# Message-walk vector operands moved into PSUM: the node-position row and the per-group edge weights

A Trainium2 kernel in raw Bass, reviewed for correctness before it was run.

## The reference

~~~python
import numpy as np
import jax
import jax.numpy as jnp
def _softmax(x, axis=-1):
    return jax.nn.softmax(x, axis=axis)
def _gelu(x):
    return jax.nn.gelu(x, approximate=True)
def _silu(x):
    return jax.nn.silu(x)
def _sigmoid(x):
    return jax.nn.sigmoid(x)
def _layernorm(x, axis=-1, eps=1e-05):
    m = jnp.mean(x, axis=axis, keepdims=True)
    v = jnp.var(x, axis=axis, keepdims=True)
    return (x - m) / jnp.sqrt(v + eps)
def _scatter_add(tgt, idx, src, axis=0):
    return tgt.at[idx].add(src)
def _segment_sum(src, seg, n):
    return jax.ops.segment_sum(src, seg, n)
kernel_name = 'mk_gps_d1_gnn_r8_bff0fb'
def setup_inputs(seed: int=0):
    np.random.seed(seed)
    _w = jnp.asarray
    def _rec_inputs():
        import jax
        import jax.numpy as jnp
        _gk = jax.random.key(seed)
        x = -0.0001126 + 1 * jax.random.normal(jax.random.fold_in(_gk, 1), (6250, 256), jnp.float32)
        src = jax.random.randint(jax.random.fold_in(_gk, 2), (200000,), 0, 6250, jnp.int32)
        dst = jax.random.randint(jax.random.fold_in(_gk, 3), (200000,), 0, 6250, jnp.int32)
        _o = jnp.argsort(dst, stable=True)
        src = src[_o]
        dst = dst[_o]
        return (x, src, dst)
    x, src, dst = _rec_inputs()
    def _L0_gnn_setup():
        import jax, jax.numpy as jnp
        import numpy as np
        N, IN_CH, HID, HEADS, OUT_CH, E = (3750, 256, 128, 4, 256, 60000)
        NEG_SLOPE = 0.2
        def gat_conv(x, W, a_src, a_dst, bias, src, dst, heads, out_ch, concat):
            n = x.shape[0]
            h = (x @ W).reshape(n, heads, out_ch)
            al_s = jnp.einsum('nhc,hc->nh', h, a_src)
            al_d = jnp.einsum('nhc,hc->nh', h, a_dst)
            logits = jax.nn.leaky_relu(al_s[src] + al_d[dst], NEG_SLOPE)
            m = jax.lax.stop_gradient(jax.ops.segment_max(logits, dst, num_segments=n))
            e = jnp.exp(logits - m[dst])
            denom = jax.ops.segment_sum(e, dst, num_segments=n)
            alpha = e / denom[dst]
            msg = h[src] * alpha[:, :, None]
            out = jax.ops.segment_sum(msg, dst, num_segments=n)
            out = out.reshape(n, heads * out_ch) if concat else out.mean(axis=1)
            return out + bias
        key = jax.random.key(seed)
        ks = jax.random.split(key, 12)
        s = lambda fin: 1.0 / np.sqrt(fin)
        return {'x': jax.random.normal(ks[0], (N, IN_CH), jnp.float32), 'edge_index': jax.random.randint(ks[1], (2, E), 0, N, jnp.int32), 'W1': jax.random.normal(ks[2], (IN_CH, HEADS * HID), jnp.float32) * s(IN_CH), 'a_src1': jax.random.normal(ks[3], (HEADS, HID), jnp.float32) * s(HID), 'a_dst1': jax.random.normal(ks[4], (HEADS, HID), jnp.float32) * s(HID), 'b1': jnp.zeros((HEADS * HID,), jnp.float32), 'prelu_w': jnp.asarray(0.25, jnp.float32), 'W2': jax.random.normal(ks[5], (HEADS * HID, OUT_CH), jnp.float32) * s(HEADS * HID), 'a_src2': jax.random.normal(ks[6], (1, OUT_CH), jnp.float32) * s(OUT_CH), 'a_dst2': jax.random.normal(ks[7], (1, OUT_CH), jnp.float32) * s(OUT_CH), 'b2': jnp.zeros((OUT_CH,), jnp.float32)}
    _L0_gnn_all = _L0_gnn_setup()
    _L0_gnn_in = {k: v for k, v in _L0_gnn_all.items() if k in ('W1', 'a_src1', 'a_dst1', 'b1', 'prelu_w', 'W2', 'a_src2', 'a_dst2', 'b2')}
    del _L0_gnn_all
    def _L0_mix_setup():
        import jax, jax.numpy as jnp
        import numpy as np
        import math
        EMBED = 256
        HEADS = 4
        HEAD_DIM = EMBED // HEADS
        OUT_DIM = 256
        LN_EPS = 1e-05
        def _qkv_init(key):
            spread = math.sqrt(3.0 / EMBED)
            gain, delta = (0.01, 0.01)
            w = jax.random.uniform(key, (EMBED, EMBED), minval=-spread, maxval=spread) * gain
            return w + delta * jnp.eye(EMBED, dtype=w.dtype)
        def _layer_norm(x, g, b):
            mu = jnp.mean(x, axis=-1, keepdims=True)
            var = jnp.mean(jnp.square(x - mu), axis=-1, keepdims=True)
            return (x - mu) * jax.lax.rsqrt(var + LN_EPS) * g + b
        def _split_heads(x, B, S):
            return x.reshape(B, S, HEADS, HEAD_DIM).transpose(0, 2, 1, 3)
        key = jax.random.key(seed)
        ks = jax.random.split(key, 6)
        seq = jax.random.normal(ks[0], (4, 1024, EMBED), dtype=jnp.float32)
        wq = _qkv_init(ks[1])
        wk = _qkv_init(ks[2])
        wv = _qkv_init(ks[3])
        bound = 1.0 / math.sqrt(EMBED)
        wo = jax.random.uniform(ks[4], (OUT_DIM, EMBED), minval=-bound, maxval=bound)
        bo = jax.random.uniform(ks[5], (OUT_DIM,), minval=-bound, maxval=bound)
        ln_k_g = jnp.ones((HEAD_DIM,), jnp.float32)
        ln_k_b = jnp.zeros((HEAD_DIM,), jnp.float32)
        ln_v_g = jnp.ones((HEAD_DIM,), jnp.float32)
        ln_v_b = jnp.zeros((HEAD_DIM,), jnp.float32)
        return {'seq': seq, 'wq': wq, 'wk': wk, 'wv': wv, 'wo': wo, 'bo': bo, 'ln_k_g': ln_k_g, 'ln_k_b': ln_k_b, 'ln_v_g': ln_v_g, 'ln_v_b': ln_v_b}
    _L0_mix_all = _L0_mix_setup()
    _L0_mix_in = {k: v for k, v in _L0_mix_all.items() if k in ('wq', 'wk', 'wv', 'wo', 'bo', 'ln_k_g', 'ln_k_b', 'ln_v_g', 'ln_v_b')}
    del _L0_mix_all
    def _L0_ffn_setup():
        import jax, jax.numpy as jnp
        import numpy as np
        TOP_K = 2
        key = jax.random.key(seed)
        ks = jax.random.split(key, 4)
        B, L, D, H, E = (8, 512, 256, 1024, 8)
        s = 0.02
        return {'x': jax.random.normal(ks[0], (B, L, D), jnp.float32), 'Wg': jax.random.normal(ks[1], (D, E), jnp.float32) * s, 'bg': jnp.zeros((E,), jnp.float32), 'W1': jax.random.normal(ks[2], (E, D, H), jnp.float32) * s, 'b1': jnp.zeros((E, H), jnp.float32), 'W2': jax.random.normal(ks[3], (E, H, D), jnp.float32) * s, 'b2': jnp.zeros((E, D), jnp.float32)}
    _L0_ffn_all = _L0_ffn_setup()
    _L0_ffn_in = {k: v for k, v in _L0_ffn_all.items() if k in ('Wg', 'bg', 'W1', 'b1', 'W2', 'b2')}
    del _L0_ffn_all
    return {'x': x, 'src': src, 'dst': dst, 'L0_gnn_W1': _L0_gnn_in['W1'], 'L0_gnn_a_src1': _L0_gnn_in['a_src1'], 'L0_gnn_a_dst1': _L0_gnn_in['a_dst1'], 'L0_gnn_b1': _L0_gnn_in['b1'], 'L0_gnn_prelu_w': _L0_gnn_in['prelu_w'], 'L0_gnn_W2': _L0_gnn_in['W2'], 'L0_gnn_a_src2': _L0_gnn_in['a_src2'], 'L0_gnn_a_dst2': _L0_gnn_in['a_dst2'], 'L0_gnn_b2': _L0_gnn_in['b2'], 'L0_mix_wq': _L0_mix_in['wq'], 'L0_mix_wk': _L0_mix_in['wk'], 'L0_mix_wv': _L0_mix_in['wv'], 'L0_mix_wo': _L0_mix_in['wo'], 'L0_mix_bo': _L0_mix_in['bo'], 'L0_mix_ln_k_g': _L0_mix_in['ln_k_g'], 'L0_mix_ln_k_b': _L0_mix_in['ln_k_b'], 'L0_mix_ln_v_g': _L0_mix_in['ln_v_g'], 'L0_mix_ln_v_b': _L0_mix_in['ln_v_b'], 'L0_ffn_Wg': _L0_ffn_in['Wg'], 'L0_ffn_bg': _L0_ffn_in['bg'], 'L0_ffn_W1': _L0_ffn_in['W1'], 'L0_ffn_b1': _L0_ffn_in['b1'], 'L0_ffn_W2': _L0_ffn_in['W2'], 'L0_ffn_b2': _L0_ffn_in['b2']}
def reference(x, src, dst, L0_gnn_W1, L0_gnn_a_src1, L0_gnn_a_dst1, L0_gnn_b1, L0_gnn_prelu_w, L0_gnn_W2, L0_gnn_a_src2, L0_gnn_a_dst2, L0_gnn_b2, L0_mix_wq, L0_mix_wk, L0_mix_wv, L0_mix_wo, L0_mix_bo, L0_mix_ln_k_g, L0_mix_ln_k_b, L0_mix_ln_v_g, L0_mix_ln_v_b, L0_ffn_Wg, L0_ffn_bg, L0_ffn_W1, L0_ffn_b1, L0_ffn_W2, L0_ffn_b2):
    import jax
    import jax.numpy as jnp
    def _L0_gnn_ref(x, edge_index, W1, a_src1, a_dst1, b1, prelu_w, W2, a_src2, a_dst2, b2):
        import jax, jax.numpy as jnp
        import numpy as np
        N, IN_CH, HID, HEADS, OUT_CH, E = (3750, 256, 128, 4, 256, 60000)
        NEG_SLOPE = 0.2
        def gat_conv(x, W, a_src, a_dst, bias, src, dst, heads, out_ch, concat):
            n = x.shape[0]
            h = (x @ W).reshape(n, heads, out_ch)
            al_s = jnp.einsum('nhc,hc->nh', h, a_src)
            al_d = jnp.einsum('nhc,hc->nh', h, a_dst)
            logits = jax.nn.leaky_relu(al_s[src] + al_d[dst], NEG_SLOPE)
            m = jax.lax.stop_gradient(jax.ops.segment_max(logits, dst, num_segments=n))
            e = jnp.exp(logits - m[dst])
            denom = jax.ops.segment_sum(e, dst, num_segments=n)
            alpha = e / denom[dst]
            msg = h[src] * alpha[:, :, None]
            out = jax.ops.segment_sum(msg, dst, num_segments=n)
            out = out.reshape(n, heads * out_ch) if concat else out.mean(axis=1)
            return out + bias
        n = x.shape[0]
        loop = jnp.arange(n, dtype=edge_index.dtype)
        src = jnp.concatenate([edge_index[0], loop])
        dst = jnp.concatenate([edge_index[1], loop])
        h = gat_conv(x, W1, a_src1, a_dst1, b1, src, dst, HEADS, HID, concat=True)
        h = jnp.where(h >= 0, h, prelu_w * h)
        z = gat_conv(h, W2, a_src2, a_dst2, b2, src, dst, 1, OUT_CH, concat=False)
        return z
    def _L0_mix_ref(seq, wq, wk, wv, wo, bo, ln_k_g, ln_k_b, ln_v_g, ln_v_b):
        import jax, jax.numpy as jnp
        import numpy as np
        import math
        EMBED = 256
        HEADS = 4
        HEAD_DIM = EMBED // HEADS
        OUT_DIM = 256
        LN_EPS = 1e-05
        def _qkv_init(key):
            spread = math.sqrt(3.0 / EMBED)
            gain, delta = (0.01, 0.01)
            w = jax.random.uniform(key, (EMBED, EMBED), minval=-spread, maxval=spread) * gain
            return w + delta * jnp.eye(EMBED, dtype=w.dtype)
        def _layer_norm(x, g, b):
            mu = jnp.mean(x, axis=-1, keepdims=True)
            var = jnp.mean(jnp.square(x - mu), axis=-1, keepdims=True)
            return (x - mu) * jax.lax.rsqrt(var + LN_EPS) * g + b
        def _split_heads(x, B, S):
            return x.reshape(B, S, HEADS, HEAD_DIM).transpose(0, 2, 1, 3)
        B, S, _ = seq.shape
        q = _split_heads(seq @ wq.T, B, S)
        k = _split_heads(seq @ wk.T, B, S)
        v = _split_heads(seq @ wv.T, B, S)
        k = _layer_norm(k, ln_k_g, ln_k_b)
        v = _layer_norm(v, ln_v_g, ln_v_b)
        kv = jnp.einsum('bhsd,bhse->bhde', k, v) / S
        ga = jnp.einsum('bhsd,bhde->bhse', q, kv)
        ga = ga.transpose(0, 2, 1, 3).reshape(B, S, EMBED)
        return ga @ wo.T + bo
    def _L0_ffn_ref(x, Wg, bg, W1, b1, W2, b2):
        import jax, jax.numpy as jnp
        import numpy as np
        TOP_K = 2
        B, L, D = x.shape
        E = W1.shape[0]
        xf = x.reshape(-1, D)
        gate_logits = xf @ Wg + bg
        top_w, top_i = jax.lax.top_k(gate_logits, TOP_K)
        top_w = jax.nn.softmax(top_w, axis=-1)
        w_dense = jnp.sum(jax.nn.one_hot(top_i, E, dtype=xf.dtype) * top_w[..., None], axis=1)
        out = jnp.zeros_like(xf)
        for e in range(E):
            h = jax.nn.gelu(xf @ W1[e] + b1[e], approximate=False)
            out = out + w_dense[:, e:e + 1] * (h @ W2[e] + b2[e])
        return out.reshape(B, L, D)
    edge_index = jnp.stack([src, dst])
    xn = _layernorm(x, axis=-1)
    x = x + _L0_gnn_ref(xn, edge_index, L0_gnn_W1, L0_gnn_a_src1, L0_gnn_a_dst1, L0_gnn_b1, L0_gnn_prelu_w, L0_gnn_W2, L0_gnn_a_src2, L0_gnn_a_dst2, L0_gnn_b2) + _L0_mix_ref(xn[None], L0_mix_wq, L0_mix_wk, L0_mix_wv, L0_mix_wo, L0_mix_bo, L0_mix_ln_k_g, L0_mix_ln_k_b, L0_mix_ln_v_g, L0_mix_ln_v_b)[0]
    x = x + _L0_ffn_ref(_layernorm(x, axis=-1)[None], L0_ffn_Wg, L0_ffn_bg, L0_ffn_W1, L0_ffn_b1, L0_ffn_W2, L0_ffn_b2)[0]
    return x
_drawn_inputs = setup_inputs
def setup_inputs(seed=0):
    import zlib
    import numpy as np
    out = dict(_drawn_inputs(seed))
    spreads = {'L0_gnn_b1': (0.0, 0.1),
     'L0_gnn_b2': (0.0, 0.1),
     'L0_mix_ln_k_g': (1.0, 0.6),
     'L0_mix_ln_k_b': (0.0, 0.8),
     'L0_mix_ln_v_g': (1.0, 0.6),
     'L0_mix_ln_v_b': (0.0, 0.8),
     'L0_ffn_bg': (0.0, 0.283),
     'L0_ffn_b1': (0.0, 0.308),
     'L0_ffn_b2': (0.0, 0.1)}
    factors = {'L0_gnn_a_dst1': 24.208,
     'L0_gnn_a_src2': 21.594,
     'L0_gnn_a_dst2': 64.0,
     'L0_mix_wq': 6.863,
     'L0_mix_wk': 7.263,
     'L0_mix_wv': 7.437,
     'L0_mix_wo': 6.791,
     'L0_mix_bo': 3.206}
    for name, (base, spread) in spreads.items():
        noise = np.random.default_rng([zlib.crc32(name.encode()), seed]).standard_normal(out[name].shape)
        drawn = base * np.exp(spread * noise) if base else spread * noise
        out[name] = jnp.asarray(drawn.astype(out[name].dtype))
    for name, factor in factors.items():
        out[name] = (out[name] * factor).astype(out[name].dtype)
    return out
~~~

## The kernel before

This version passed the check below.

Parts that the change does not touch are left out, as marked.

~~~python
from contextlib import ExitStack
import concourse.bass as bass
from concourse import mybir
ALU = mybir.AluOpType
ACT = mybir.ActivationFunctionType
F32 = mybir.dt.float32
I32 = mybir.dt.int32
BF16 = mybir.dt.bfloat16
AX_X = mybir.AxisListType.X
P = 128
N = 6250
D = 256
DK = D // P
NT = -(-N // P)
NP = NT * P
LAST = N - (NT - 1) * P
U = 7
TRIPS = NT // U
UPARTS = ((0, 4), (4, U))
assert TRIPS * U == NT
EDGES = 200000
TPS = 2
BLOCK_BITS = (P * TPS).bit_length() - 1
BLOCKS = -(-EDGES // (P * TPS))
C = BLOCKS * TPS
EP = C * P
HEADS1 = 4
F1 = 512
MIX_HEADS = 8
HD = 64
EPS = 1e-5
SLOPE = 0.2
BIG = 1e30
W = P
NW = NP // W
STEPS = BLOCKS + NW - 1
SJ = -(-STEPS // P)
SP = SJ * P
G = 2
RING = 6
SETS = 3
AHEAD = 2
ROW_TILES = -(-C // P)
GATHERS = 4
LANDINGS = 4
CHUNK = 4
FAR = 2.0 ** 100
OUT_OF_RANGE = 1 << 20
NEXP = 8
HID = 1024
TT = (2 * N + NEXP * (P - 1)) // P
SLOTS = TT * P
class Memory:
# ... lines 54 to 59 left out
    def sb(self, name, shape, dt=F32):
        return self.ctx.enter_context(self.nc.sbuf_tensor(f"{self.stage}_{name}", shape, dt))
    def ps(self, name, shape, dt=F32):
        return self.ctx.enter_context(self.nc.psum_tensor(f"{self.stage}_{name}", shape, dt))
    def swdge_sem(self, name):
        self.sems.append(self.program.enter_context(self.nc.semaphore(f"{self.stage}_{name}")))
        return self.sems[-1]
    def sem(self, name, starts=0):
        self.sems.append(self.ctx.enter_context(self.nc.semaphore(f"{self.stage}_{name}")))
# ... lines 69 to 86 left out
def constants(nc, k):
    with nc.Block() as block:
        @block.gpsimd
        def _(pool):
# ... lines 91 to 97 left out
            nc.gpsimd.tensor_copy(k["node"][:, :], k["node_i"][:, :])
            nc.gpsimd.tensor_copy(k["count"][:, :], k["count_i"][:, :])
def node_pass(nc, k, d):
    with ExitStack() as ctx:
# ... lines 102 to 134 left out
        mix = m.sb("mix", [P, DK, D])
        pT = m.ps("pT", [P, 2, 512])
        pH = m.ps("pH", [P, 2, F1])
        pKV = m.ps("pKV", [P, 2, F1])
        pA = m.ps("pA", [P, 512])
        pS = m.ps("pS", [P, 4, P])
        first_i = m.sb("first_i", [1, C], I32)
        first_f = m.sb("first_f", [1, C])
# ... lines 143 to 148 left out
        XPARTS = [(c, min(c + 10, NT)) for c in range(0, NT, 10)]
# ... lines 150 to 179 left out
        WLOADS = 14
# ... lines 181 to 444 left out
def edge_pass(nc, k, d):
    with ExitStack() as ctx:
# ... lines 447 to 471 left out
        dst_f = m.sb("dst_f", [P, SJ, TPS * P])
        pT = m.ps("pT", [P, 2, 4, P])
        pR = m.ps("pR", [P, 512])
        pO = m.ps("pO", [P, 512])
        tiles_ready = m.sem("tiles_ready")
        runs_in = m.swdge_sem("runs_in")
# ... lines 478 to 489 left out
        QUADS = SJ * TPS // 2
# ... lines 491 to 594 left out
def attention_pass(nc, k, d, layer, H, attn):
    with ExitStack() as ctx:
        m = Memory(nc, ctx, f"attn{layer}")
        LOOKED = ROW_TILES if H == 1 else 2 * CHUNK
        GROUPS = (C - LOOKED * P) // GATHERS if LOOKED < ROW_TILES else 0
        assert not GROUPS or LOOKED * P + GROUPS * GATHERS == C and P % LANDINGS == 0
        CHUNKS = [range(t, min(t + CHUNK, LOOKED)) for t in range(0, LOOKED, CHUNK)]
        NQ = len(CHUNKS)
# ... lines 603 to 634 left out
        carried = m.sb("carried", [P, 2 * H])
        pPlace = m.ps("pPlace", [P, 2, 512])
        pTile = m.ps("pTile", [P, 2, 512])
        pTerm = m.ps("pTerm", [P, 2, CHUNK // 2, 512])
        pF, pE, pK = pPlace[:, 0, :], pPlace[:, 1, :], pTile[:, 0, :]
        by_place = target[:, :, :].rearrange("p c h -> p (c h)")[:, 0:P * LOOKED * H].rearrange("p (r j h) -> p r j h", r=P, h=H)
        terms_stored = m.sem("terms_stored")
# ... lines 642 to 674 left out
        SCANS = [(H, True), (2 * H, False), (H, False)]
# ... lines 676 to 687 left out
        with nc.Block() as block:
# ... lines 689 to 777 left out
            def _(pe):
# ... lines 779 to 819 left out
                for r, (n, _) in enumerate(SCANS):
# ... lines 821 to 823 left out
                    pe.wait_ge(carry_scanned, r + 1)
                    nc.tensor.transpose(pK[:, 0:n], row_scan[0:n, 0:P], k["ident"][0:n, 0:n]).then_inc(carry_back, 1)
            @block.vector
            def _(dve):
# ... lines 828 to 892 left out
                def run_scan(r, of, to):
# ... lines 894 to 909 left out
                    dve.wait_ge(carry_back, r + 1)
                    nc.vector.tensor_copy(carried[:, 0:n], pK[:, 0:n])
                    dve.drain()
                    for h in range(n):
                        nc.vector.tensor_tensor_scan(to(h), mark[:, :], of(h), carried[:, h:h + 1], op0, op1)
                    dve.drain()
                def leaky(ap):
                    nc.vector.scalar_tensor_tensor(out=ap, in0=ap, scalar=SLOPE, in1=ap, op0=ALU.mult, op1=ALU.max)
                    dve.drain()
                run_scan(0, lambda h: term[:, :, h], lambda h: scan[:, :, h])
                dve.sem_inc(peaks_ready, 1)
                dve.wait_ge(node_peaks_in, 16 * NT)
                nc.vector.scalar_tensor_tensor(out=peak[:, :, :], in0=spread(k["no_edges"][:, :], 2, H), scalar=-BIG,
                                               in1=node_in[:, :, :], op0=ALU.mult, op1=ALU.add)
                nc.vector.tensor_tensor(logit[:, :, :], attn[:, :, 0:H], attn[:, :, H:2 * H], ALU.add)
                dve.drain()
                nc.vector.tensor_tensor(peak[:, :, :], peak[:, :, :], attn[:, :, 0:H], ALU.max)
                dve.drain()
                nc.vector.tensor_tensor(peak[:, :, :], peak[:, :, :], attn[:, :, H:2 * H], ALU.add)
                dve.drain()
                leaky(logit[:, :, :])
                leaky(peak[:, :, :])
                nc.vector.tensor_tensor(logit[:, :, :], logit[:, :, :], peak[:, :, :], ALU.subtract).then_inc(self_ready, 1)
                nc.vector.tensor_copy(node_out[:, :, 0:H], attn[:, :, H:2 * H])
                nc.vector.tensor_copy(node_out[:, :, H:2 * H], peak[:, :, :])
                dve.drain()
                dve.sem_inc(node_ready, 1)
                dve.wait_ge(target_in, 16)
                run_scan(1, lambda h: target[:, :, h], lambda h: target[:, :, h])
                nc.vector.tensor_tensor(term[:, :, :], term[:, :, :], target[:, :, 0:H], ALU.add)
                dve.drain()
                leaky(term[:, :, :])
                nc.vector.tensor_tensor(term[:, :, :], term[:, :, :], target[:, :, H:2 * H], ALU.subtract).then_inc(logits_ready, 1)
                dve.wait_ge(weights_ready, 1)
                run_scan(2, lambda h: term[:, :, h], lambda h: scan[:, :, h])
                dve.sem_inc(sums_ready, 1)
def weight_table(nc, k, d, layer, H):
    with ExitStack() as ctx:
        m = Memory(nc, ctx, f"table{layer}")
        rows = m.sb("rows", [P, SJ, TPS * P * H])
        turned = m.sb("turned", [P, 2, P, TPS, H])
        pT = m.ps("pT", [P, 2, TPS, 4, P])
        rows_in = m.swdge_sem("rows_in")
        done = m.sem("done")
        copied = m.sem("copied")
        stored = [m.sem("stored0"), m.sem("stored1")]
        m.clear_semaphores()
        with nc.Block() as block:
            @block.gpsimd
            def _(pool):
                for j in range(SJ):
                    pool.indirect_dma_start(rows[:, j, :], None, d["weights"][H].rearrange("(c e) h -> c (e h)", e=TPS * P),
                                            bass.IndirectOffsetOnAxis(ap=k["etile_i"][:, j:j + 1], axis=0)).then_inc(rows_in, 16)
            @block.tensor
            def _(pe):
                pe.wait_ge(rows_in, 16 * SJ)
                for j in range(SJ):
                    if j >= 2:
                        pe.wait_ge(copied, j - 1)
                    for u in range(TPS):
                        for h in range(H):
                            last = nc.tensor.transpose(pT[:, j % 2, u, h, :],
                                                       rows[:, j, u * P * H:(u + 1) * P * H].rearrange("p (e h) -> p h e", h=H)[:, h, :],
                                                       k["ident"][:, :])
                    last.then_inc(done, 1)
            @block.vector
            def _(dve):
                for j in range(SJ):
                    dve.wait_ge(done, j + 1)
                    if j >= 2:
                        dve.wait_ge(stored[j % 2], 16 * (j // 2))
                    for u in range(TPS):
                        last = nc.vector.tensor_copy(turned[:, j % 2, :, u, :], pT[:, j % 2, u, 0:H, :].rearrange("p h s -> p s h"))
                    last.then_inc(copied, 1)
            @block.sync
            def _(sp):
                for j in range(SJ):
                    sp.wait_ge(copied, j + 1)
                    sp.dma_start(d["step_weights"][H][:, j * P * TPS * H:(j + 1) * P * TPS * H],
                                 turned[:, j % 2, :, :, :].rearrange("p s u h -> p (s u h)")).then_inc(stored[j % 2], 16)
                sp.wait_ge(stored[0], 16 * (-(-SJ // 2)))
                sp.wait_ge(stored[1], 16 * (SJ // 2))
def self_messages(nc, k, d, layer, H, F, acc, table):
    NB = F // P
    with ExitStack() as ctx:
        m = Memory(nc, ctx, f"self{layer}")
        rows = m.sb("rows", [P, U, F])
        diag = m.sb("diag", [P, 2, H, P])
        sums = m.sb("sums", [P, NT, H])
        some_edges = m.sb("some_edges", [P, NT])
        sums_in = m.swdge_sem("sums_in")
        pM = m.ps("pM", [P, 2, 512])
        rows_in = [m.sem("rows_in0"), m.sem("rows_in1")]
        diag_ready = m.sem("diag_ready")
        multiplied = m.sem("multiplied", starts=U)
        copied = m.sem("copied", starts=1)
        m.clear_semaphores()
        with nc.Block() as block:
            @block.sync
            def _(sp):
                with sp.Fori(0, TRIPS) as i:
                    for s, (lo, hi) in enumerate(UPARTS):
                        sp.wait_ge(multiplied, i * U + hi)
                        sp.dma_start(rows[:, lo:hi, :], table.rearrange("(t p) c -> p t c", p=P)[:, bass.ds(i * U + lo, hi - lo), :]
                                     ).then_inc(rows_in[s], 16)
            @block.gpsimd
            def _(pool):
                for t in range(NT):
                    pool.indirect_dma_start(sums[:, t, :], None, d["sums"][H],
                                            bass.IndirectOffsetOnAxis(ap=k["last_i"][:, t:t + 1], axis=0)).then_inc(sums_in, 16)
            @block.vector
            def _(dve):
                with dve.Fori(0, TRIPS) as i:
                    for j in range(U):
                        t = i * U + j
                        dve.wait_ge(multiplied, i * U + max(j - 1, 0) + U)
                        nc.vector.tensor_tensor(diag[:, j % 2, :, :], spread(k["ident"][:, :], 1, H),
                                                spread(k["self_weight"][:, t, 0:H], 2, P), ALU.mult).then_inc(diag_ready, 1)
                nc.vector.tensor_scalar(some_edges[:, :], k["no_edges"][:, :], -1.0, 1.0, ALU.mult, ALU.add)
                dve.drain()
                dve.wait_ge(sums_in, 16 * NT)
                nc.vector.tensor_tensor(sums[:, :, :], sums[:, :, :], spread(some_edges[:, :], 2, H), ALU.mult)
                dve.drain()
                nc.vector.tensor_tensor(sums[:, :, :], sums[:, :, :], k["self_weight"][:, :, 0:H], ALU.add)
                dve.drain()
                nc.vector.reciprocal(k["rdenom"][:, :, 0:H], sums[:, :, :])
            @block.tensor
            def _(pe):
                with pe.Fori(0, TRIPS) as i:
                    for j in range(U):
                        t = i * U + j
                        pe.wait_ge(rows_in[part_of(j)], 16 * (i + 1))
                        pe.wait_ge(diag_ready, t + 1)
                        after(pe, copied, i * U + max(j - 1, 0))
                        for b in range(NB):
                            last = nc.tensor.matmul(pM[:, j % 2, b * P:(b + 1) * P], rows[:, j, b * P:(b + 1) * P],
                                                    diag[:, j % 2, b % H, :], start=True, stop=True)
                        last.then_inc(multiplied, 1)
            @block.scalar
            def _(act):
                with act.Fori(0, TRIPS) as i:
                    for j in range(U):
                        t = i * U + j
                        act.wait_ge(multiplied, t + 1 + U)
                        nc.scalar.copy(acc[:, 0:NB, bass.ds(t * P, P)],
                                       pM[:, j % 2, 0:F].rearrange("p (b n) -> p b n", n=P)).then_inc(copied, 1)
def message_pass(nc, k, d, layer, H, F, acc, table):
    NB = F // P
    GROUPS = -(-STEPS // G)
    WTRIPS = -(-(GROUPS - AHEAD) // RING)
    HV = H if H == 1 else H - 1
    GT = G * TPS
    assert (WTRIPS * RING + AHEAD) * G <= SP and AHEAD <= SETS and 2 * SETS == RING
    with ExitStack() as ctx:
        m = Memory(nc, ctx, f"walk{layer}")
        index = m.sb("index", [P, RING, G, TPS], I32)
        rows = m.sb("rows", [P, RING, GT, F])
        stepw = m.sb("stepw", [P, 2, SETS * GT * H])
        hit = m.sb("hit", [P, 2, GT, W])
        placed = m.sb("placed", [P, SETS, GT, H, W])
        pM = m.ps("pM", [P, SETS * G, 512])
        index_ready = m.sem("index_ready")
        index_seen = m.sem("index_seen")
        rows_in = [m.swdge_sem(f"rows_in{r}") for r in range(RING)]
        stepw_in = [m.sem("stepw_in0"), m.sem("stepw_in1")]
        hit_ready = m.sem("hit_ready")
        placed_ready = m.sem("placed_ready")
        last_head_ready = m.sem("last_head_ready", starts=2)
        multiplied = m.sem("multiplied", starts=RING * G)
        added = m.sem("added", starts=SETS * G)
        def loop(eng, body):
            with eng.Fori(0, WTRIPS) as i:
                for r in range(RING):
                    body(i * RING + r, r, i)
            for r in range(AHEAD):
                body(WTRIPS * RING + r, r, WTRIPS)
        m.clear_semaphores()
        with nc.Block() as block:
            @block.sync
            def _(sp):
                def load(q, half, n):
                    sp.dma_start(stepw[:, half, 0:n * GT * H],
                                 d["step_weights"][H][:, bass.ds(q * (GT * H), n * GT * H)]).then_inc(stepw_in[half], 16)
                for half in range(2):
                    load(half * SETS, half, SETS)
                with sp.Fori(1, WTRIPS) as i:
                    for half in range(2):
                        q = i * RING + half * SETS
                        sp.wait_ge(multiplied, q * G + (RING - SETS) * G)
                        load(q, half, SETS)
                sp.wait_ge(multiplied, WTRIPS * RING * G + (RING - SETS) * G)
                load(WTRIPS * RING, 0, AHEAD)
            @block.scalar
            def _(act):
                def bring_index(q, r, trip):
                    act.wait_ge(multiplied, q * G + G)
                    nc.scalar.copy(index[:, r, :, :], k["src_step"][:, bass.ds(q * G, G), :]).then_inc(index_ready, 1)
                def place_last_head(q, r, trip):
                    s, half = r % SETS, r // SETS
                    act.wait_ge(multiplied, q * G + (RING - SETS + 1) * G)
                    act.wait_ge(stepw_in[half], 16 * (trip + 1))
                    act.wait_ge(hit_ready, q + 1)
                    for a in range(GT):
                        w = (s * GT + a) * H + HV
                        last = nc.scalar.activation(placed[:, s, a, HV, :], hit[:, r % 2, a, :], ACT.Copy,
                                                    scale=stepw[:, half, w:w + 1])
                    last.then_inc(last_head_ready, 1)
                if HV == H:
                    loop(act, bring_index)
                else:
                    for r in range(AHEAD):
                        bring_index(r, r, 0)
                    with act.Fori(0, WTRIPS) as i:
                        for r in range(RING):
                            bring_index(i * RING + r + AHEAD, (r + AHEAD) % RING, i)
                            place_last_head(i * RING + r, r, i)
                    for r in range(AHEAD):
                        place_last_head(WTRIPS * RING + r, r, WTRIPS)
            @block.gpsimd
            def _(pool):
                def gather(q, r, trip):
                    pool.wait_ge(index_ready, q + 1)
                    pool.sem_inc(index_seen, 1)
                    for a in range(G):
                        for u in range(TPS):
                            pool.indirect_dma_start(rows[:, r, a * TPS + u, :], None, table,
                                                    bass.IndirectOffsetOnAxis(ap=index[:, r, a, u:u + 1], axis=0)
                                                    ).then_inc(rows_in[r], 16)
                loop(pool, gather)
            @block.tensor
            def _(pe):
                def multiply(q, r, trip):
                    s = r % SETS
                    pe.wait_ge(placed_ready, q + 1)
                    if HV < H:
                        pe.wait_ge(last_head_ready, q + 1 + 2)
                    pe.wait_ge(rows_in[r], (trip + 1) * (16 * GT))
                    for a in range(G):
                        pe.wait_ge(added, q * G + a + 1)
                        for b in range(NB):
                            for u in range(TPS):
                                last = nc.tensor.matmul(pM[:, s * G + a, b * W:(b + 1) * W],
                                                        rows[:, r, a * TPS + u, b * P:(b + 1) * P],
                                                        placed[:, s, a * TPS + u, b % H, :], start=(u == 0), stop=(u == TPS - 1))
                        last.then_inc(multiplied, 1)
                loop(pe, multiply)
            @block.vector
            def _(dve):
                def prepare(q, r, trip):
                    s, half = r % SETS, r // SETS
                    dve.wait_ge(multiplied, (q - SETS) * G + G + RING * G)
                    if HV < H:
                        dve.wait_ge(last_head_ready, q + 1)
                    nc.vector.tensor_tensor(hit[:, r % 2, :, :], spread(k["count"][:, 0:W], 1, GT),
                                            spread(k["place"][:, bass.ds(q * G, G), :].rearrange("p g u -> p (g u)"), 2, W),
                                            ALU.is_equal).then_inc(hit_ready, 1)
                    dve.wait_ge(stepw_in[half], 16 * (trip + 1))
                    dve.wait_ge(hit_ready, q + 1)
                    nc.vector.tensor_tensor(placed[:, s, :, 0:HV, :], spread(hit[:, r % 2, :, :], 2, HV),
                                            spread(stepw[:, half, s * GT * H:(s + 1) * GT * H].rearrange("p (g h) -> p g h", h=H)[:, :, 0:HV], 3, W),
                                            ALU.mult).then_inc(placed_ready, 1)
                def add(q, r):
                    for a in range(G):
                        node = dve.value_load(k["offset"][0:1, bass.ds(q * G + a, 1)], min_val=0, max_val=NP - W)
                        dve.wait_ge(multiplied, q * G + a + 1 + RING * G)
                        dve.wait_ge(added, q * G + a + SETS * G)
                        to = acc[:, 0:NB, bass.ds(node, W)]
                        nc.vector.tensor_tensor(to, pM[:, r % SETS * G + a, 0:NB * W].rearrange("p (b w) -> p b w", w=W), to,
                                                ALU.add).then_inc(added, 1)
                for q in range(AHEAD):
                    prepare(q, q, 0)
                with dve.Fori(0, WTRIPS) as i:
                    for r in range(RING):
                        prepare(i * RING + r + AHEAD, (r + AHEAD) % RING, i + (r + AHEAD) // RING)
                        add(i * RING + r, r)
                for r in range(AHEAD):
                    add(WTRIPS * RING + r, r)
def finish_layer1(nc, k, d, acc):
    NB = F1 // P
    with ExitStack() as ctx:
        m = Memory(nc, ctx, "finish1")
        w2 = m.sb("w2", [P, NB, D + 2])
        avec = m.sb("avec", [P, 2, D])
        aprod = m.sb("aprod", [P, NB, D])
        bias = m.sb("bias", [P, NB])
        slope = m.sb("slope", [P, 1])
        diag = m.sb("diag", [P, 2, HEADS1, P])
        norm = m.sb("norm", [P, 2, NB, P])
        pos = m.sb("pos", [P, 2, NB, P])
        neg = m.sb("neg", [P, 2, NB, P])
        z = m.sb("z", [P, 2, NB, P])
        h_out = m.sb("h_out", [P, U, D])
        pR = m.ps("pR", [P, 2, 512])
        pH = m.ps("pH", [P, 2, 512])
        weights_in = m.sem("weights_in")
        weights_ready = m.sem("weights_ready")
        diag_ready = m.sem("diag_ready")
        spread_out = m.sem("spread_out", starts=1)
        normed = m.sem("normed", starts=1)
        pos_ready = m.sem("pos_ready")
        z_ready = m.sem("z_ready", starts=1)
        multiplied = m.sem("multiplied", starts=1)
        h_copied = m.sem("h_copied", starts=1)
        h_stored = [m.sem("h_stored0"), m.sem("h_stored1")]
        h_free = [m.sem("h_free0", starts=1), m.sem("h_free1", starts=1)]
        zero = m.sb("zero", [P, SLOTS * D // P // 30])
        zeros_stored = m.swdge_sem("zeros_stored")
        m.clear_semaphores()
        with nc.Block() as block:
            @block.gpsimd
            def _(pool):
                nc.gpsimd.memset(zero[:, :], 0.0)
                pool.drain()
                for a in range(30):
                    w = SLOTS * D // P // 30
                    pool.dma_start(d["xs"].rearrange("(p s) c -> p (s c)", p=P)[:, a * w:(a + 1) * w], zero[:, :]).then_inc(zeros_stored, 16)
                pool.wait_ge(zeros_stored, 16 * 30)
            @block.sync
            def _(sp):
                loads = [(w2[:, :, 0:D], d["w2"].rearrange("(b p) c -> p b c", p=P)), (avec[:, 0:1, :], d["a_src2"].partition_broadcast(P)),
                         (avec[:, 1:2, :], d["a_dst2"].partition_broadcast(P)), (slope[:, :], d["prelu_w"].partition_broadcast(P))]
                for to, of in loads:
                    sp.dma_start(to, of).then_inc(weights_in, 16)
                sp.dma_start(bias[:, :], d["b1"].rearrange("(b p) -> p b", p=P), allow_slow_non_contiguous=True).then_inc(weights_in, 16)
                with sp.Fori(0, TRIPS) as i:
                    for s, (lo, hi) in enumerate(UPARTS):
                        after(sp, h_copied, i * U + hi)
                        sp.dma_start(d["h2"].rearrange("(t p) c -> p t c", p=P)[:, bass.ds(i * U + lo, hi - lo), :],
                                     h_out[:, lo:hi, :]).then_inc(h_stored[s], 16)
                        sp.wait_ge(h_stored[s], 16 * (i + 1))
                        sp.sem_inc(h_free[s], 1)
            @block.vector
            def _(dve):
                dve.wait_ge(weights_in, 16 * 5)
                for s in range(2):
                    nc.vector.tensor_tensor(aprod[:, :, :], w2[:, :, 0:D], spread(avec[:, s, :], 1, NB), ALU.mult)
                    dve.drain()
                    nc.vector.tensor_reduce(w2[:, :, D + s], aprod[:, :, :], AX_X, ALU.add)
                    dve.drain()
                dve.sem_inc(weights_ready, 1)
                nc.vector.tensor_scalar(slope[:, :], slope[:, :], -1.0, None, ALU.mult)
                dve.drain()
                def diagonal(i, t, j):
                    after(dve, spread_out, i * U + max(j - 1, 0))
                    nc.vector.tensor_tensor(diag[:, j % 2, :, :], spread(k["ident"][:, :], 1, HEADS1),
                                            spread(k["rdenom"][:, t, :], 2, P), ALU.mult).then_inc(diag_ready, 1)
                def normalise(t, j):
                    b = j % 2
                    after(dve, spread_out, t + 1)
                    nc.vector.tensor_tensor(norm[:, b, :, :], acc[:, 0:NB, bass.ds(t * P, P)],
                                            pR[:, b, :].rearrange("p (b n) -> p b n", n=P), ALU.mult)
                    dve.drain()
                    nc.vector.tensor_tensor(norm[:, b, :, :], norm[:, b, :, :], spread(bias[:, :], 2, P), ALU.add).then_inc(normed, 1)
                def prelu(i, t, j):
                    dve.wait_ge(pos_ready, t + 1)
                    after(dve, multiplied, i * U + max(j - 1, 0))
                    nc.vector.scalar_tensor_tensor(out=z[:, j % 2, :, :], in0=neg[:, j % 2, :, :], scalar=slope[:, 0:1],
                                                   in1=pos[:, j % 2, :, :], op0=ALU.mult, op1=ALU.add).then_inc(z_ready, 1)
                with dve.Fori(0, TRIPS) as i:
                    diagonal(i, i * U, 0)
                    for j in range(U):
                        t = i * U + j
                        if j + 1 < U:
                            diagonal(i, t + 1, j + 1)
                        normalise(t, j)
                        if j:
                            prelu(i, t - 1, j - 1)
                    prelu(i, i * U + U - 1, U - 1)
            @block.scalar
            def _(act):
                def parts(i, t, j):
                    after(act, normed, t + 1)
                    after(act, z_ready, i * U + max(j - 1, 0))
                    nc.scalar.activation(pos[:, j % 2, :, :], norm[:, j % 2, :, :], ACT.Relu)
                    nc.scalar.activation(neg[:, j % 2, :, :], norm[:, j % 2, :, :], ACT.Relu, scale=-1.0).then_inc(pos_ready, 1)
                def copy_out(i, t, j):
                    after(act, multiplied, t + 1)
                    act.wait_ge(h_free[part_of(j)], i + 1)
                    nc.scalar.copy(k["attn2"][:, t, :], pH[:, j % 2, D:D + 2])
                    nc.scalar.copy(h_out[:, j, :], pH[:, j % 2, 0:D]).then_inc(h_copied, 1)
                with act.Fori(0, TRIPS) as i:
                    for j in range(U):
                        parts(i, i * U + j, j)
                        if j:
                            copy_out(i, i * U + j - 1, j - 1)
                    copy_out(i, i * U + U - 1, U - 1)
            @block.tensor
            def _(pe):
                pe.wait_ge(weights_ready, 1)
                def spread_norm(i, t, j):
                    pe.wait_ge(diag_ready, t + 1)
                    after(pe, normed, i * U + max(j - 1, 0))
                    nc.tensor.matmul(pR[:, j % 2, :], k["ones"][:, :], diag[:, j % 2, :, :].rearrange("p h n -> p (h n)"),
                                     start=True, stop=True).then_inc(spread_out, 1)
                def multiply(i, t, j):
                    after(pe, z_ready, t + 1)
                    after(pe, h_copied, i * U + max(j - 1, 0))
                    for b in range(NB):
                        last = nc.tensor.matmul(pH[:, j % 2, 0:D + 2], z[:, j % 2, b, :], w2[:, b, :], start=(b == 0), stop=(b == NB - 1))
                    last.then_inc(multiplied, 1)
                with pe.Fori(0, TRIPS) as i:
                    spread_norm(i, i * U, 0)
                    for j in range(U):
                        if j + 1 < U:
                            spread_norm(i, i * U + j + 1, j + 1)
                        if j:
                            multiply(i, i * U + j - 1, j - 1)
                    multiply(i, i * U + U - 1, U - 1)
def finish_layer2(nc, k, d, acc):
    with ExitStack() as ctx:
        m = Memory(nc, ctx, "finish2")
        x1 = m.sb("x1", [P, NT, D])
        y = m.sb("y", [P, NT, D])
        part = m.sb("part", [P, 2, DK, P])
        basein = m.sb("basein", [P, U, D])
        stats = m.sb("stats", [P, NT, 6])
        mean = m.sb("mean", [P, NT])
        half = m.sb("half", [P, NT])
        var = m.sb("var", [P, NT])
        rstd = m.sb("rstd", [P, NT])
        eps = m.sb("eps", [P, 1])
        yT = m.sb("yT", [P, 2, DK, P])
        ycur = m.sb("ycur", [P, 2, D])
        wg = m.sb("wg", [P, DK, NEXP])
        bg = m.sb("bg", [P, NEXP])
        logits = m.sb("logits", [P, NT, NEXP])
        code = m.sb("code", [P, NT, NEXP])
        first = m.sb("first", [P, NT, NEXP])
        second = m.sb("second", [P, NT, NEXP])
        work = m.sb("work", [P, NT, NEXP])
# ... lines 1340 to 1350 left out
        expert = m.sb("expert", [1, TT])
        pT = m.ps("pT", [P, 2, 512])
        pG = m.ps("pG", [P, 2, 512])
        pB = m.ps("pB", [P, 512])
        pC = m.ps("pC", [P, 512])
        loads_in = m.sem("loads_in")
        tri_ready = m.sem("tri_ready")
# ... lines 1358 to 1377 left out
        with nc.Block() as block:
# ... lines 1379 to 1459 left out
            def _(dve):
# ... lines 1461 to 1500 left out
                dve.drain()
                nc.vector.tensor_scalar(rank8[:, :], k["count"][:, 0:NEXP], -1.0, float(NEXP), ALU.mult, ALU.add)
                dve.drain()
                for s, to in enumerate((first, second)):
# ... lines 1505 to 1567 left out
                for e in range(1, NEXP):
                    nc.vector.scalar_tensor_tensor(out=expert[:, :], in0=k["count"][0:1, 0:TT], scalar=tile_start[0:1, e:e + 1],
                                                   in1=expert[:, :], op0=ALU.is_ge, op1=ALU.add)
                    dve.drain()
# ... lines 1572 to 1584 left out
def expert_pass(nc, k, d):
    HC = HID // P
    RX = 3
    SX = 5
    UE = RX * SX
    ETRIPS = TT // UE
    assert ETRIPS * UE == TT
    with ExitStack() as ctx:
# ... lines 1593 to 1601 left out
        out = m.sb("out", [P, SX, D])
        pX = m.ps("pX", [P, 512])
        pH = m.ps("pH", [P, 2, 512])
        pG = m.ps("pG", [P, HC, P])
        pO = m.ps("pO", [P, RX, 512])
        bias_in = m.sem("bias_in")
        weights_in = [m.swdge_sem("w1_in"), m.swdge_sem("w2_in")]
# ... lines 1609 to 1794 left out
def build_program(nc, d, until=99):
    with ExitStack() as ctx:
        Memory.program = ctx
        m = Memory(nc, ctx, "all")
        k = dict(
            ident=m.sb("ident", [P, P]), ones=m.sb("ones", [P, P]), node_i=m.sb("node_i", [P, NT], I32),
            count_i=m.sb("count_i", [P, P], I32), node=m.sb("node", [P, NT]), count=m.sb("count", [P, P]),
            attn1=m.sb("attn1", [P, NT, 2 * HEADS1]), attn2=m.sb("attn2", [P, NT, 2]),
            tiles_leq=m.sb("tiles_leq", [P, NT]), no_edges=m.sb("no_edges", [P, NT]), last_i=m.sb("last_i", [P, NT], I32),
# ... lines 1804 to 1809 left out
        def scratch(name, shape, dt=F32):
            return nc.dram_tensor(f"s_{name}", shape, dt, kind="Internal").ap()
# ... lines 1812 to 1830 left out
        with nc.sbuf_tensor("acc1", [P, F1 // P, NP], F32) as acc:
# ... lines 1832 to 1838 left out
        with nc.sbuf_tensor("acc2", [P, DK, NP], F32) as acc:
# ... lines 1840 to 1867 left out
def kernel(**inputs):
# ... lines 1869 to 1873 left out
    d = {n[3:-5]: nc.dram_tensor(n, a.shape, mybir.dt.from_np(a.dtype), kind="ExternalInput").ap()
         for n, a in arrays.items()}
    d["out"] = nc.dram_tensor("out_dram", (N, D), F32, kind="ExternalOutput").ap()
# ... lines 1877 to 1879 left out
~~~

## The change

The vector engine's placement work in `message_pass` used two SBUF inputs per instruction, and such an instruction competes with GpSimd for the shared SBUF read interface while GpSimd drives the row gathers. The change takes one PSUM bank, copies the position row `k["count"]` there once, and copies each group's step weights there just before use. The comparison that builds `hit` and the product that builds `placed` then each read one input from SBUF and one from PSUM. A new semaphore, `factor_ready`, orders the weight copy before the product, and the arithmetic stays the same.

~~~diff
--- before.py
+++ after.py
@@ -1067,13 +1067,17 @@
         stepw = m.sb("stepw", [P, 2, SETS * GT * H])
         hit = m.sb("hit", [P, 2, GT, W])
         placed = m.sb("placed", [P, SETS, GT, H, W])
         pM = m.ps("pM", [P, SETS * G, 512])
+        pK = m.ps("pK", [P, 512])
+        count = pK[:, 0:W]
+        factor = pK[:, W:W + GT * HV]
         index_ready = m.sem("index_ready")
         index_seen = m.sem("index_seen")
         rows_in = [m.swdge_sem(f"rows_in{r}") for r in range(RING)]
         stepw_in = [m.sem("stepw_in0"), m.sem("stepw_in1")]
         hit_ready = m.sem("hit_ready")
+        factor_ready = m.sem("factor_ready")
         placed_ready = m.sem("placed_ready")
         last_head_ready = m.sem("last_head_ready", starts=2)
         multiplied = m.sem("multiplied", starts=RING * G)
         added = m.sem("added", starts=SETS * G)
@@ -1159,15 +1163,19 @@
                     s, half = r % SETS, r // SETS
                     dve.wait_ge(multiplied, (q - SETS) * G + G + RING * G)
                     if HV < H:
                         dve.wait_ge(last_head_ready, q + 1)
-                    nc.vector.tensor_tensor(hit[:, r % 2, :, :], spread(k["count"][:, 0:W], 1, GT),
+                    nc.vector.tensor_tensor(hit[:, r % 2, :, :], spread(count, 1, GT),
                                             spread(k["place"][:, bass.ds(q * G, G), :].rearrange("p g u -> p (g u)"), 2, W),
                                             ALU.is_equal).then_inc(hit_ready, 1)
                     dve.wait_ge(stepw_in[half], 16 * (trip + 1))
+                    nc.vector.tensor_copy(factor.rearrange("p (g h) -> p g h", h=HV),
+                                          stepw[:, half, s * GT * H:(s + 1) * GT * H].rearrange("p (g h) -> p g h", h=H)[:, :, 0:HV]
+                                          ).then_inc(factor_ready, 1)
                     dve.wait_ge(hit_ready, q + 1)
+                    dve.wait_ge(factor_ready, q + 1)
                     nc.vector.tensor_tensor(placed[:, s, :, 0:HV, :], spread(hit[:, r % 2, :, :], 2, HV),
-                                            spread(stepw[:, half, s * GT * H:(s + 1) * GT * H].rearrange("p (g h) -> p g h", h=H)[:, :, 0:HV], 3, W),
+                                            spread(factor.rearrange("p (g h) -> p g h", h=HV), 3, W),
                                             ALU.mult).then_inc(placed_ready, 1)
                 def add(q, r):
                     for a in range(G):
                         node = dve.value_load(k["offset"][0:1, bass.ds(q * G + a, 1)], min_val=0, max_val=NP - W)
@@ -1175,8 +1183,10 @@
                         dve.wait_ge(added, q * G + a + SETS * G)
                         to = acc[:, 0:NB, bass.ds(node, W)]
                         nc.vector.tensor_tensor(to, pM[:, r % SETS * G + a, 0:NB * W].rearrange("p (b w) -> p b w", w=W), to,
                                                 ALU.add).then_inc(added, 1)
+                nc.vector.tensor_copy(count, k["count"][:, 0:W])
+                dve.drain()
                 for q in range(AHEAD):
                     prepare(q, q, 0)
                 with dve.Fori(0, WTRIPS) as i:
                     for r in range(RING):
~~~

## The check

The check is the build for the chip, then a run in the instruction-level simulator with its race detector on. The run must end, and the outputs must be finite and agree with the reference within bounds. The ways it can end:

A. it passes
B. a data race: two accesses to the same memory (SBUF, PSUM or DRAM) that nothing orders, a PSUM bank conflict among them
C. a semaphore race: a wait that different increments can meet, or an increment or clear that is not ordered with a wait and can change what the wait sees
D. deadlock or hang: instructions wait on each other for ever, whether the build finds the cycle, the simulator stops, or the run times out
E. NaN or inf turns up in an output or on the way
F. wrong values: finite, but they differ from the reference by more than the check allows
G. a read of memory that was never written or still holds another tile's data, or an access out of bounds
H. the build refuses the kernel: no space, an operand or instruction that the hardware rules do not allow, or a check of the builder such as low-precision accumulation
I. the chip stops the program with an error

## The review, before the run

**Least trusted: reuse of `factor`.** It has one buffer, `pK[:, W:W + GT * HV]`, rewritten for every group. The vector engine writes it with `tensor_copy(...).then_inc(factor_ready, 1)` and reads it in the `placed` product. The read after the write is ordered by `dve.wait_ge(factor_ready, q + 1)`. The reverse direction, group q+1's copy over group q's read, has no semaphore of its own.

- In the steady loop `add` stands between two `prepare` calls. Its second step waits on `added`, so its first add has finished. That add was issued after the previous `placed`, and an in-order engine has then finished `placed` too.
- In the prologue the order is `placed(0)`, `hit(1)`, `factor(1)`, with no wait on anything later than `placed(0)`. The same holds from `placed(1)` to `factor(2)`, because the first `add` follows `prepare(2)`.

These two places rest only on program order within one engine. That order is physically sound. The vector queue is strict FIFO, and the later copy's writes follow the earlier product's reads through the pipeline. The hazard measured in the Trainium skill's "VectorE: DVE Perf Modes" page is read-after-write on one engine, and that direction is covered here. A detector that demands a completion for every same-engine write after read would report a race here. The old code does not settle this: `hit(q+2)` over `placed(q)` at H = 1 has the wait on `hit_ready` for `hit(q+1)` in between.

**`count`.** It is written once before the prologue, followed by `dve.drain()`, and only read afterwards. Safe.

**`hit`.** Two buffers, as before. ScalarE's read is released by `last_head_ready`, and the vector read-after-write by `hit_ready`. Unchanged.

**`stepw`.** Its vector reader is now the copy instead of the product. The copy comes after `dve.wait_ge(stepw_in[half], 16 * (trip + 1))`. Its completion is awaited before `placed`, which leads through `placed_ready` and `multiplied` to the next load on the sync queue. The reload is still ordered after the read. `place_last_head` still reads `stepw` directly, under its old waits.

**Semaphore counts.** STEPS = 782 + 48 = 830, GROUPS = 415, WTRIPS = 69. `prepare` runs 2 + 69·6 = 416 times, q = 0 to 415. Each run increments `factor_ready` once and then waits for q + 1, so every wait is met exactly by its own copy. Only the vector engine increments or waits on it. It is created before `m.clear_semaphores()`. No new cycle of waits appears. Half 0 of `stepw` is loaded 1 + 68 + 1 = 70 times, matching trip 69's wait for 16·70.

**PSUM space.** `pM` takes SETS·G = 6 banks and `pK` one, so 7 of 8. `node_pass` alone allocates 2+2+2+1+1 = 8 banks, so no PSUM tensor stays live across stages. Within `pK` the columns used are 128 + 4·3 = 140 for H = 4 and 132 for H = 1, below 512.

**Bank conflicts.** Only the vector engine touches `pK`. TensorE writes the separate `pM` banks, and ScalarE touches no PSUM in this pass.

**Operand rules.** `hit` reads PSUM `count` and SBUF `place`. `placed` reads SBUF `hit` and PSUM `factor`. Each has one PSUM tensor input, within the limit in the Trainium skill's "PSUM — Partial Sum Buffer" page. PSUM as in1 is already used by `normalise` with `pR`. PSUM writes are fp32, hence 4-byte.

**Shapes.** `factor` viewed as `[P, GT, HV]` matches the sliced `stepw` view. `spread(..., 3, W)` gives `[P, 4, HV, 128]`, the shape of the old operand, also for HV = 1. `count` and `factor` are locals and do not shadow `k["count"]`.

**Uninitialised reads.** Both regions are written over all 128 partitions before being read. The written-bits affect only matmuls, and none targets this bank.

**Numerics.** Both copies are fp32 to fp32, and the comparison and product are unchanged.

Every suspicion closes on a line of code except the single-buffered `factor`, which closes on in-order execution of one engine.

A 0.61, B 0.31, C 0.01, D 0.01, E 0.01, F 0.01, G 0.01, H 0.02, I 0.01

Forecast: A

## The result

The version failed with a data race.

~~~text
RaceCondition: Single-core race (core 0)
WRITE(walk1_pK) without proper synchronization with prior op READ(walk1_pK) which is DVE instruction #1308, but this WRITE is only synchronized with DVE instructions through #1307.
Prior Instruction I-4075 : DVE TensorTensor wait:S[walk1_factor_ready]>=1 out=[dt.float32@walk1_placed_set:[[6144, 128], [512, 4], [1, 384]]] in=[dt.float32@walk1_hit_set:[[1024, 128], [128, 4], [0, 3], [1, 128]], dt.float32@walk1_pK_set+128:[[512, 128], [1, 12], [0, 128]]] op=AluOpType.mult  update:S[walk1_placed_ready]++1
Current Instruction I-4080 : DVE TensorCopy wait:S[walk1_stepw_in0]>=16 out=[dt.float32@walk1_pK_set+128:[[512, 128], [1, 12]]] in=[dt.float32@walk1_stepw_set+16:[[96, 128], [4, 4], [1, 3]]]  update:S[walk1_factor_ready]++1
~~~

## The repair

A later version passed the same check. Against the failing version:

~~~diff
--- before.py
+++ after.py
@@ -1162,18 +1162,20 @@
                 def prepare(q, r, trip):
                     s, half = r % SETS, r // SETS
                     dve.wait_ge(multiplied, (q - SETS) * G + G + RING * G)
                     if HV < H:
                         dve.wait_ge(last_head_ready, q + 1)
                     nc.vector.tensor_tensor(hit[:, r % 2, :, :], spread(count, 1, GT),
                                             spread(k["place"][:, bass.ds(q * G, G), :].rearrange("p g u -> p (g u)"), 2, W),
                                             ALU.is_equal).then_inc(hit_ready, 1)
                     dve.wait_ge(stepw_in[half], 16 * (trip + 1))
+                    if not isinstance(q, int) or q > 0:
+                        dve.wait_ge(placed_ready, q)
                     nc.vector.tensor_copy(factor.rearrange("p (g h) -> p g h", h=HV),
                                           stepw[:, half, s * GT * H:(s + 1) * GT * H].rearrange("p (g h) -> p g h", h=H)[:, :, 0:HV]
                                           ).then_inc(factor_ready, 1)
                     dve.wait_ge(hit_ready, q + 1)
                     dve.wait_ge(factor_ready, q + 1)
                     nc.vector.tensor_tensor(placed[:, s, :, 0:HV, :], spread(hit[:, r % 2, :, :], 2, HV),
                                             spread(factor.rearrange("p (g h) -> p g h", h=HV), 3, W),
                                             ALU.mult).then_inc(placed_ready, 1)
                 def add(q, r):
~~~

## Why

The change gives the vector engine a scratch region, `factor = pK[:, W:W + GT * HV]`, with one buffer. Every `prepare` writes it with `nc.vector.tensor_copy(factor...)` and then reads it in the `placed` product. The read after the write is ordered by `dve.wait_ge(factor_ready, q + 1)`. Nothing was added to order the next group's copy after the previous group's product.

The operands in the message identify the pair.

- **The prior read.** It is a multiply that waits for `S[walk1_factor_ready]>=1`, so q + 1 = 1 and this is the product of q = 0.
- **The current write.** It is a copy that reads `walk1_stepw_set+16`. In layer 1, GT * H = 4 * 4 = 16, so the offset means s = 1 and half 0. Its wait `S[walk1_stepw_in0]>=16` means trip 0. That is q = 1, the second `prepare` of the prologue.

The vector engine's order there is hit(0), copy(0), product(0), hit(1), copy(1). The waits between product(0) and copy(1) are these:

- `multiplied`: (1 - 3) * 2 + 2 + 12 = 10, and the semaphore starts at RING * G = 12.
- `last_head_ready`: q + 1 = 2, and it starts at 2.
- `stepw_in[0]`: 16, raised by a DMA that does not depend on the product.

None of them proves that product(0) has finished. The vector engine's last wait on its own work was `factor_ready >= 1`, which proves copy(0) complete. The read is #1308. If standalone waits are not numbered, copy(0) just before it is #1307, which fits "only synchronized with DVE instructions through #1307". The message does not print #1307, so that identification is inferred.

By the same reading copy(2) over product(1) was open as well. Before copy(2) come `multiplied >= 12`, met at the start, `stepw_in[0] >= 16`, already met before copy(0), and `last_head_ready >= 3`, which ScalarE raises after it has used hit(0). From q = 3 on, an `add` stands between. Its second step waits for its own first addition, which is issued after the previous product. The wording "through" suggests that such a wait would cover the product. The message reports one race, so neither point is shown by it.

The old version had no such region: the product read `stepw` directly. Its other intermediate, `hit`, has two buffers. When hit(q + 2) overwrites what product(q) read, the wait on `hit_ready` for hit(q + 1), issued after product(q), has already passed.

The repair adds two lines before the copy: `if not isinstance(q, int) or q > 0:` and `dve.wait_ge(placed_ready, q)`. Each product increments `placed_ready` once on completion and the semaphore starts at 0. A value of q therefore means that products 0 to q - 1 have finished reading `factor`.

The wait cannot deadlock, because those products come earlier on the same queue and none waits for this copy. The `if` only skips the empty wait for zero at q = 0. In the loop q is not a Python int, so the wait is always issued there; from q = 3 on it may be redundant.

This is a real ordering by completion and not a way round the checker. The rest of the repair diff is unchanged context. The bank layout, the `count` row with its `dve.drain()`, and the `factor_ready` counts passed as they were.

## On a chip

Harm on a chip looks unlikely but is not shown: the Trainium skill's PSUM page calls the vector queue strict FIFO, and hit(1) runs between the read and the overwriting copy. The VectorE performance-mode page warns that the pipeline flush after each vector instruction is not a data-visibility fence, but what it measured is read-after-write, so harmlessness of this write-after-read is an inference.

## The review in hindsight

The review found the exact place. It listed "`placed(0)`, `hit(1)`, `factor(1)`, with no wait on anything later than `placed(0)`" and added that a detector demanding a completion "would report a race here". It then chose A, with 0.31 on B.

The step that went wrong is resting the forecast on "That order is physically sound". That sentence is about what the hardware would do, while the check runs a race detector, and nothing cited supported the view that program order on one engine would more likely than not satisfy that detector.

The printed code gave a hint the other way. In `finish_layer1` the loop over `aprod` has a `dve.drain()` after the `tensor_reduce`. Between its two rounds the next multiply reads `w2[:, :, 0:D]` and `avec`, not the column just written, so there the drain serves to order the overwrite of `aprod` after its read. After the last round the same drain precedes `dve.sem_inc(weights_ready, 1)`, so it is a hint and not proof. The review also worked out that `hit` was covered by a wait on a later vector instruction. That shows the passing version never leaned on bare program order at that place, so the place lent no support to A.

The semaphore counts, bank count and operand rules were right.

## What to carry to other kernels

When a change adds a scratch buffer that one engine both writes and reads each trip, check two edges: the read after the write, and the next write after the read. The race detector in this run wanted the second edge proved by a completion, even with both instructions on the same engine. Check the prologue separately, because waits that give the order in the steady loop may be missing there or already met by starting values. In this kernel the edge was closed by a wait, for the count of the previous group, on the semaphore that the reading instruction already increments.
